# A change to a kernel

A Trainium2 kernel in raw Bass. Each change is traced through the code before it is run; then its result is given, and at the end why.

## The inputs

From the reference program:

~~~python
kernel_name = 'mk_metaformer_d1_conv_nchw256_r4_e2d788'
_drawn_inputs = setup_inputs
def setup_inputs(seed: int=0):
    np.random.seed(seed)
    _w = jnp.asarray
    def _rec_inputs():
        import jax
        import jax.numpy as jnp
        _gk = jax.random.key(seed)
        x = -0.000125 + 0.9999 * jax.random.normal(jax.random.fold_in(_gk, 1), (32, 64, 16, 16), jnp.float32)
        return x
    x = _rec_inputs()
    def _L0_conv_setup():
        import jax, jax.numpy as jnp
        import numpy as np
        _E2M1_GRID = np.array([0.0, 0.5, 1.0, 1.5, 2.0, 3.0, 4.0, 6.0], dtype=np.float32)
        _E2M1_MIDS = np.array([0.25, 0.75, 1.25, 1.75, 2.5, 3.5, 5.0], dtype=np.float32)
        _BLOCK = 16
        def fake_quant_nvfp4(t):
            shape = t.shape
            v = t.reshape(-1, _BLOCK)
            amax = jnp.max(jnp.abs(v), axis=-1, keepdims=True)
            exp = jnp.ceil(jnp.log2(jnp.maximum(amax, jnp.float32(1e-30)) / 6.0))
            scale = jnp.where(amax > 0, jnp.exp2(exp), jnp.float32(1.0))
            u = v / scale
            a = jnp.abs(u)
            grid = jnp.asarray(_E2M1_GRID, dtype=t.dtype)
            mids = jnp.asarray(_E2M1_MIDS, dtype=t.dtype)
            idx = jnp.digitize(a, mids)
            q = jnp.sign(u) * grid[idx]
            return (q * scale).reshape(shape)
        key = jax.random.key(seed)
        kx, kw = jax.random.split(key)
        x = jax.random.normal(kx, (32, 64, 16, 16), dtype=jnp.float32)
        w = jax.random.normal(kw, (64, 64, 3, 3), dtype=jnp.float32) * 0.05
        return {'x': x, 'w': w}
    _L0_conv_all = _L0_conv_setup()
    _L0_conv_in = {k: v for k, v in _L0_conv_all.items() if k in ('w',)}
    del _L0_conv_all
    def _L0_ffn_setup():
        import jax, jax.numpy as jnp
        import numpy as np
        B, T, D, H, E = (16, 1024, 64, 128, 8)
        key = jax.random.key(seed)
        ks = jax.random.split(key, 5)
        x = jax.random.normal(ks[0], (B, T, D), dtype=jnp.float32)
        gate_w = jax.random.normal(ks[1], (D, E), dtype=jnp.float32) * 0.02
        gate_b = jnp.zeros((E,), dtype=jnp.float32)
        W1 = jax.random.normal(ks[2], (E, D, H), dtype=jnp.float32) * 0.02
        b1 = jnp.zeros((E, H), dtype=jnp.float32)
        W2 = jax.random.normal(ks[3], (E, H, D), dtype=jnp.float32) * 0.02
        b2 = jnp.zeros((E, D), dtype=jnp.float32)
        return {'x': x, 'gate_w': gate_w, 'gate_b': gate_b, 'W1': W1, 'b1': b1, 'W2': W2, 'b2': b2}
    _L0_ffn_all = _L0_ffn_setup()
    _L0_ffn_in = {k: v for k, v in _L0_ffn_all.items() if k in ('gate_w', 'gate_b', 'W1', 'b1', 'W2', 'b2')}
    del _L0_ffn_all
    return {'x': x, 'L0_conv_w': _L0_conv_in['w'], 'L0_ffn_gate_w': _L0_ffn_in['gate_w'], 'L0_ffn_gate_b': _L0_ffn_in['gate_b'], 'L0_ffn_W1': _L0_ffn_in['W1'], 'L0_ffn_b1': _L0_ffn_in['b1'], 'L0_ffn_W2': _L0_ffn_in['W2'], 'L0_ffn_b2': _L0_ffn_in['b2']}
def setup_inputs(seed=0):
    import zlib
    import numpy as np
    out = dict(_drawn_inputs(seed))
    spreads = {'L0_ffn_gate_b': (0.0, 0.666), 'L0_ffn_b1': (0.0, 0.8), 'L0_ffn_b2': (0.0, 0.592)}
    factors = {'L0_ffn_gate_w': 5.115, 'L0_ffn_W1': 8.0, 'L0_ffn_W2': 8.0}
    for name, (base, spread) in spreads.items():
        noise = np.random.default_rng([zlib.crc32(name.encode()), seed]).standard_normal(out[name].shape)
        drawn = base * np.exp(spread * noise) if base else spread * noise
        out[name] = jnp.asarray(drawn.astype(out[name].dtype))
    for name, factor in factors.items():
        out[name] = (out[name] * factor).astype(out[name].dtype)
    return out
~~~

## The kernel

This version passes the check below. Parts that the changes do not touch are left out, as marked.

~~~python
import concourse.bass as bass
from concourse import mybir
from contextlib import ExitStack
IMAGES, CH, SIDE = 32, 64, 16
PIX = SIDE * SIDE
EXPERTS, HIDDEN = 8, 128
TAPS = 9
PAIRS = IMAGES // 2
NCH = 8
COLS = PAIRS * PIX
W = COLS // NCH
TILES = W // 128
GROUPS = 2 * TILES
CTOK = GROUPS * 128
BLK = 16
PAD = SIDE + 2
HALF_IN = CH // 2
# ... lines 18 to 25 stand in the diff
SIGN_BIT = -0x80000000
ABS_MASK = 0x7FFFFFFF
MAGIC = 1.5 * 2.0 ** 22
ONE_BITS_2 = 0x7F000000
BELOW_4_3 = 1.33333325386047363281
AMAX_FLOOR = 1e-30
WSCALE = 2.0 ** 13
E2M1_MIDS = (5.0, 3.5, 2.5, 1.75, 1.25, 0.75, 0.25)
def program(nc, x, conv_w, gate_w, gate_b, W1, b1, W2, b2, out):
    fp32, fp16, bf16 = mybir.dt.float32, mybir.dt.float16, mybir.dt.bfloat16
    i32, u32 = mybir.dt.int32, mybir.dt.uint32
    ALU, ACT, AX = mybir.AluOpType, mybir.ActivationFunctionType, mybir.AxisListType
    ds = bass.ds
    x_d = x.rearrange("(q r) c h w -> (r c) q (h w)", r=2)
    out_d = out.rearrange("(q r) c h w -> (r c) q (h w)", r=2)
# ... lines 41 to 46 stand in the diff
        def sb(name, shape, dt=fp32):
            return ctx.enter_context(nc.sbuf_tensor(name, shape, dt))
        def sem(name):
            return ctx.enter_context(nc.semaphore(name))
# ... lines 51 to 57 stand in the diff
        xT = sb("xT", [128, NCH * CTOK], fp16)
        ssum = sb("ssum", [128, NCH, GROUPS])
# ... lines 60 to 70 left out
        sel2 = sb("sel2", [128, GROUPS, EXPERTS])
        sel = sb("sel", [128, GROUPS, EXPERTS])
# ... lines 73 to 82 stand in the diff
        stack_id = sb("stack_id", [128, CH], bf16)
        iota_i = sb("iota_i", [128, GROUPS, EXPERTS], i32)
        iota_e = sb("iota_e", [128, GROUPS, EXPERTS])
        eps1 = sb("eps1", [128, 1])
# ... lines 87 to 93 stand in the diff
        w_amax = sb("w_amax", [128, EXPERTS + 1])
        w_gmax = sb("w_gmax", [128, EXPERTS + 1])
        w_pow = sb("w_pow", [128, EXPERTS + 1])
# ... lines 97 to 105 stand in the diff
        CWN = HALF_IN * TAPS
        cw_u, cw_a, cw_n, cw_m = (scratch[:, 2 * NW + k * CWN:2 * NW + (k + 1) * CWN] for k in range(4))
        cw_steps = scratch[:, 2 * NW + 4 * CWN:2 * NW + 11 * CWN].rearrange("p (k n) -> p k n", k=7)
        BLKS = W // BLK
        amax, bscale = (scratch[:, (6 + k) * NW:(6 + k) * NW + NCH * BLKS].rearrange("p (c b) -> p c b", c=NCH)
# ... lines 111 to 114 left out
        cw_scale = sb("cw_scale", [128, WBLK])
# ... lines 116 to 128 stand in the diff
        border_zero = sem("border_zero")
        w_amax_ready = sem("w_amax_ready")
        w_gmax_ready = sem("w_gmax_ready")
        w_inv_ready = sem("w_inv_ready")
# ... lines 133 to 138 left out
        cw_level_ready = sem("cw_level_ready")
# ... lines 140 to 147 stand in the diff
        ss1 = sem("ss1")
        std1 = sem("std1")
# ... lines 150 to 155 stand in the diff
        exponent_ready = sem("exponent_ready")
        magic_ready = sem("magic_ready")
# ... lines 158 to 164 stand in the diff
        std2 = sem("std2")
        rstd2 = sem("rstd2")
        xn2_ready = sem("xn2_ready")
        xh_ready = sem("xh_ready")
# ... lines 169 to 172 left out
        z_ready = sem("z_ready")
        exp_ready = sem("exp_ready")
# ... lines 175 to 190 stand in the diff
            held = []
            for k, (_, v) in enumerate(waits):
                if not isinstance(v, int):
                    if (eng.engine, k) not in turn:
                        turn[eng.engine, k] = eng.alloc_register(f"count{k}")
                    eng.reg_mov(turn[eng.engine, k], v)
                    v = turn[eng.engine, k]
                held.append(v)
            eng.wait_ge(const_ready, 5)
            for (s, _), v in zip(waits, held):
                eng.wait_ge(s, v)
        def bank(b, n=W):
            return ps[:, ds(b * W, n)]
# ... lines 204 to 206 left out
        def _(sp):
# ... lines 208 to 240 stand in the diff
            def link(ins):
                count[0] += 1
                ins.then_inc(pool_link, 1)
                pool.wait_ge(pool_link, count[0])
# ... lines 245 to 250 left out
            pool.affine_select(out=center[:, :], in_=center[:, :], fill=1.0 - 1.0 / CH, **diag).then_inc(const_ready, 1)
            pool.affine_select(out=identf[:, :], in_=identf[:, :], fill=1.0, **diag).then_inc(const_ready, 1)
# ... lines 253 to 256 left out
            pool.affine_select(out=stack_id[:, :], in_=stack_id[:, :], fill=1.0, compare_op=ALU.not_equal,
                               base=-CH, pattern=[[-1, CH]], channel_multiplier=1).then_inc(const_ready, 1)
            pool.memset(eps1[:, :], LN1_EPS)
            pool.memset(eps2[:, :], LN2_EPS)
            link(pool.iota(iota_i[:, :, :], pattern=[[0, GROUPS], [1, EXPERTS]], base=0, channel_multiplier=0))
# ... lines 262 to 267 stand in the diff
            link(last)
            pool.wait_ge(w_amax_ready, 1)
            pool.partition_all_reduce(w_gmax[:, :], w_amax[:, :], 128, bass.bass_isa.ReduceOp.max).then_inc(w_gmax_ready, 1)
            link(pool.tensor_tensor(cw_steps[:, 0:3, :], cw_steps[:, 0:3, :], cw_steps[:, 3:6, :], ALU.add))
# ... lines 272 to 278 stand in the diff
                               w_inv[:, 0:EXPERTS].unsqueeze(2).to_broadcast([128, EXPERTS, HIDDEN]), ALU.mult)
            pool.tensor_tensor(w_sc[:, NW:NW + EXPERTS], w_raw[:, NW:NW + EXPERTS],
# ... lines 281 to 319 stand in the diff
            def deviation(c, summed, eps, ready):
                act.wait_ge(summed, c + 1)
                act.activation(std[:, ds(c, 1), :], ssum[:, ds(c, 1), :], ACT.Sqrt, bias=eps[:, 0:1],
                               scale=1.0 / CH).then_inc(ready, 1)
# ... lines 324 to 326 left out
            with act.Fori(1, NCH) as c:
# ... lines 328 to 337 stand in the diff
                lanes = slice(r * CH, (r + 1) * CH)
# ... lines 339 to 344 stand in the diff
                               xn[:, ds(c * W, W)].rearrange("p (t r c) -> p t r c", r=2, c=CH), ACT.Copy).then_inc(xh_ready, 1)
            def take_xT(c):
                act.wait_ge(hlT_ready, c + 1)
                act.activation(xT[:, ds(c * CTOK, CTOK)], ps[:, :].bitcast(fp16)[:, ds(c * CTOK, CTOK)], ACT.Copy).then_inc(xT_ready, 1)
            def exponential(c):
                act.wait_ge(z_ready, c + 1)
                act.activation(ex[:, ds(c, 1), :, :], ex[:, ds(c, 1), :, :], ACT.Exp).then_inc(exp_ready, 1)
            for step in range(NCH + 6):
# ... lines 353 to 358 left out
                if 0 <= step - 5 < NCH:
# ... lines 360 to 385 stand in the diff
            base = [0]
            def link(ins, stand=False):
                count[0] += 1
                ins.then_inc(dve_link, 1)
                if stand:
# ... lines 391 to 403 stand in the diff
            link(dve.tensor_reduce(cw_max[:, :], blocks(cw), AX.X, ALU.max, apply_absolute_value=True))
            link(dve.tensor_scalar(cw_max[:, :], cw_max[:, :], AMAX_FLOOR, BELOW_4_3, ALU.max, ALU.mult))
# ... lines 406 to 408 left out
            link(dve.tensor_scalar(cw_inv[:, :], cw_inv[:, :], 4.0, None, ALU.mult))
            link(dve.tensor_tensor(blocks(cw_u), blocks(cw), wide(cw_inv), ALU.mult))
# ... lines 411 to 423 stand in the diff
                dve.wait_ge(squared, c + 1)
                dve.tensor_reduce(ssum[:, ds(c, 1), :].rearrange("p z g -> p (z g)"),
                                  by_group(work[:, ds(c * W, W)]), AX.X, ALU.add).then_inc(summed, 1)
            def invert(c, deviations, inverted):
                dve.wait_ge(deviations, c + 1)
                dve.reciprocal(rstd[:, ds(c, 1), :], std[:, ds(c, 1), :]).then_inc(inverted, 1)
            def normalise(c, inverted, ready):
                dve.wait_ge(inverted, c + 1)
                dve.tensor_tensor(by_group(xn[:, ds(c * W, W)]), by_group(bank(c)), wide_groups(rstd, c),
                                  ALU.mult).then_inc(ready, 1)
            def layernorm(squared, summed, deviations, inverted, ready):
                reduce_squares(0, squared, summed)
# ... lines 436 to 455 stand in the diff
            dve.wait_ge(cwx_zero, 1)
            for half in range(2):
                lanes = slice(half * CH, (half + 1) * CH)
                for r in range(2):
# ... lines 460 to 471 stand in the diff
                dve.tensor_scalar(amax[:, ds(c, 1), :], amax[:, ds(c, 1), :], AMAX_FLOOR, BELOW_4_3 * 2.0 ** 20,
                                  ALU.max, ALU.mult).then_inc(block_bound, 1)
            def block_magics(c):
                dve.wait_ge(block_bound, c + 1)
                dve.tensor_scalar(bscale[:, ds(c, 1), :].bitcast(i32), amax[:, ds(c, 1), :].bitcast(i32), EXP_MASK, MANT_TOP,
                                  ALU.bitwise_and, ALU.bitwise_or).then_inc(block_magic, 1)
            def magics(c):
                dve.wait_ge(block_magic, c + 1)
                dve.wait_ge(exponent_ready, c + 1)
                m = blk(xn[:, ds(c * W, W)])
                dve.scalar_tensor_tensor(m, m, MAGIC, bscale[:, ds(c, 1), :].rearrange("p z b -> p (z b)").unsqueeze(2).to_broadcast([128, BLKS, BLK]),
# ... lines 483 to 489 stand in the diff
            block_magics(0)
# ... lines 491 to 501 left out
            bias(NCH - 2)
# ... lines 503 to 512 stand in the diff
                dve.wait_ge(logits_done, c + 1)
                l = logit[:, ds(c, 1), :, :].rearrange("p z g e -> p (z g) e")
# ... lines 515 to 519 left out
                dve.tensor_tensor(ex[:, ds(c, 1), :, :].rearrange("p z g e -> p (z g) e"), l,
                                  m.unsqueeze(2).to_broadcast([128, GROUPS, EXPERTS]), ALU.subtract).then_inc(z_ready, 1)
            for c in range(3):
                shifted_logits(c)
            def route_copy(c):
                link(dve.tensor_copy(lcur[:, :, :], logit[:, ds(c, 1), :, :].rearrange("p z g e -> p (z g) e")), stand=True)
            def route_max(groups):
                for g in groups:
                    last = dve.max(top[:, g, :], lcur[:, g, :])
                link(last, stand=True)
            def route_index(groups):
                for g in groups:
                    last = dve.max_index(topi[:, g, :], top[:, g, :], lcur[:, g, :])
                link(last)
# ... lines 534 to 536 left out
            def route_sum(c):
                dve.wait_ge(exp_ready, c + 1)
                dve.tensor_reduce(esum[:, :], ex_of(c), AX.X, ALU.add)
            def route_select():
                dve.tensor_tensor(sel1[:, :, :], iota_e[:, :, :], wide_e(topi[:, :, 0:1]), ALU.is_equal)
                link(dve.tensor_tensor(sel2[:, :, :], iota_e[:, :, :], wide_e(topi[:, :, 1:2]), ALU.is_equal))
            def route_gates(c):
                dve.reciprocal(rsum[:, :], esum[:, :])
                link(dve.tensor_tensor(sel[:, :, :], sel1[:, :, :], sel2[:, :, :], ALU.add))
                link(dve.tensor_tensor(picked[:, :, :], ex_of(c), sel[:, :, :], ALU.mult))
                if not (isinstance(c, int) and c == 0):
# ... lines 548 to 584 stand in the diff
            route_index(range(GROUPS))
            shifted_logits(4)
            route_sum(0)
            route_select()
# ... lines 589 to 607 stand in the diff
            def center_chunk(c, src, done):
                for t in range(TILES):
                    col = c * W + t * 128
                    last = pe.matmul(ps[:, col:col + 128], src[:, col:col + 128], center[:, :], start=True, stop=True)
                last.then_inc(done, 1)
# ... lines 613 to 615 left out
            for c in range(NCH):
                if c == NCH - 2:
                    pe.wait_ge(xn1_ready, NCH)
                    pe.wait_ge(cwx_ready, 1)
                    for k in range(TAPS):
                        last = pe.matmul(ps[:, CWT + k * CH:CWT + (k + 1) * CH],
# ... lines 622 to 631 stand in the diff
                    last = pe.transpose(ps[:, col:col + 128], xn[:, col:col + 128], identf[:, :])
                last.then_inc(xnT_ready, 1)
            with pe.Fori(0, NCH) as c:
                pe.wait_ge(q_ready, c + 1)
                for k in range(TAPS):
                    last = pe.matmul(bank(c), cw_bd[:, k, :, :].rearrange("p r o -> p (r o)"),
                                     qpad[:, ds(2 * c, 2), k // 3:k // 3 + SIDE, k % 3:k % 3 + SIDE],
# ... lines 639 to 645 stand in the diff
                for g in range(GROUPS):
                    col = c * CTOK + g * 128
                    last = pe.transpose(ps[:, :].bitcast(fp16)[:, col:col + 128],
                                        hl[:, c, g, :, :].rearrange("p z c -> p (z c)"), identh[:, :])
                last.then_inc(hlT_ready, 1)
            def logits(c):
# ... lines 652 to 657 left out
                last.then_inc(logits_done, 1)
# ... lines 659 to 662 left out
                    logits(c - 2)
# ... lines 664 to 721 stand in the diff
    import numpy as np
# ... lines 723 to 735 left out
~~~

## The check

Each version is built for the chip and then run in the instruction-level simulator with its race detector on. The run must end, and the outputs must be finite and agree with the reference within bounds. A version can fail by a data race, a semaphore race, a deadlock, NaN or inf, wrong values, a read of memory that it has not written, or a refusal by the build. The simulator fills memory that was never written with NaN and refuses most reads of bytes that still belong to an earlier tile.

## Change 1, to the kernel above

~~~diff
--- before.py
+++ after.py
@@ -18,8 +18,7 @@
 WBLK = HALF_IN * TAPS // BLK
 LN1_EPS, LN2_EPS = 1e-6, 1e-5
 UNITS = EXPERTS
-P_RING = 4
-H_PAIR = [0, 1, 2, 0, 1, 2, 0, 1]
+H_RING = 4
 G2_LAG = 2
 EXP_MASK = 0x7F800000
 MANT_TOP = 0x00400000
@@ -41,6 +40,7 @@
     cw_d = conv_w.rearrange("o (f i) a b -> f o (i a b)", f=2)
     W1_d = W1.rearrange("e d h -> d e h")
     W2_d = W2.rearrange("e h d -> h e d")
+    rows = nc.dram_tensor("gate_rows", [NCH, EXPERTS * GROUPS, 128], mybir.dt.float32, kind="Internal").ap()
     row_of = lambda v: v.rearrange("(a n) -> a n", a=1)
     ctx = ExitStack()
     with ctx:
@@ -51,7 +51,7 @@
         x_sb = sb("x_sb", [128, COLS])
         x2 = sb("x2", [128, COLS])
         work = sb("work", [128, COLS])
-        p_sb = work[:, :].rearrange("p (k n) -> p k n", k=P_RING)
+        h_sb = work[:, :].rearrange("p (k n) -> p k n", k=H_RING)
         xn = sb("xn", [128, COLS])
         qpad = sb("qpad", [128, PAIRS, PAD, PAD], bf16)
         hl = sb("hl", [128, NCH, GROUPS, 2, CH], fp16)
@@ -73,10 +73,8 @@
         picked = sb("picked", [128, GROUPS, EXPERTS])
         gate = sb("gate", [128, EXPERTS, GROUPS])
         gateT = sb("gateT", [EXPERTS * GROUPS, 128])
-        gate8 = sb("gate8", [128, CTOK])
-        grow = sb("grow", [1, EXPERTS * CTOK])
-        gbc = sb("gbc", [128, EXPERTS, CTOK])
-        o_sb = sb("o_sb", [128, 2, W])
+        gbc = sb("gbc", [128, 2, EXPERTS, W])
+        y_sb = sb("y_sb", [128, H_RING, W])
         center = sb("center", [128, 128])
         identf = sb("identf", [128, 128])
         identh = sb("identh", [128, 128], fp16)
@@ -87,7 +85,7 @@
         eps2 = sb("eps2", [128, 1])
         NW = EXPERTS * HIDDEN
         w_raw = sb("w_raw", [128, NW + EXPERTS])
-        scratch = gbc[:, :, :].rearrange("p e n -> p (e n)")
+        scratch = gbc[:, :, :, :].rearrange("p s e n -> p (s e n)")
         w_sc = scratch[:, 0:NW + EXPERTS]
         w_hi = sb("w_hi", [128, NW + EXPERTS], fp16)
         w_lo = sb("w_lo", [128, NW + EXPERTS], fp16)
@@ -97,9 +95,9 @@
         w_inv = sb("w_inv", [128, EXPERTS + 1])
         w_back = sb("w_back", [128, EXPERTS + 1])
         w2_sb = sb("w2_sb", [128, EXPERTS, CH])
-        b1_raw = sb("b1_raw", [EXPERTS, HIDDEN])
-        b1_sb = sb("b1_sb", [128, EXPERTS])
-        b2_sb = sb("b2_sb", [128, CH])
+        bias_raw = sb("bias_raw", [EXPERTS, HIDDEN + 2 * CH])
+        bias_sb = sb("bias_sb", [128, 2 * EXPERTS])
+        b1_sb, b2_sb = bias_sb[:, 0:EXPERTS], bias_sb[:, EXPERTS:2 * EXPERTS]
         gb_row = sb("gb_row", [1, EXPERTS])
         gb_sb = sb("gb_sb", [128, EXPERTS])
         cw = sb("cw", [128, HALF_IN * TAPS])
@@ -116,13 +114,12 @@
         cw_x = sb("cw_x", [128, TAPS, 2, 2, HALF_IN], bf16)
         cw_bd = sb("cw_bd", [128, TAPS, 2, CH], bf16)
         ps = ctx.enter_context(nc.psum_tensor("ps", [128, 8 * W], fp32))
-        ACC, SPARE = 6, 7
+        Y, SPARE = 4, 6
         CWT = (NCH - 2) * W
-        B1T = NCH * W - 128
+        BT = NCH * W - 128
         x_in = [sem(f"x_in{c}") for c in range(NCH)]
         w_in = sem("w_in")
         cw_in = sem("cw_in")
-        w2_in = sem("w2_in")
         b_in = sem("b_in")
         const_ready = sem("const_ready")
         pool_link = sem("pool_link")
@@ -140,8 +137,8 @@
         cwx_ready = sem("cwx_ready")
         cwT_ready = sem("cwT_ready")
         cwbd_ready = sem("cwbd_ready")
-        b1T_ready = sem("b1T_ready")
-        b1_ready = sem("b1_ready")
+        bT_ready = sem("bT_ready")
+        bias_ready = sem("bias_ready")
         dve_link = sem("dve_link")
         cent1 = sem("cent1")
         sq1 = sem("sq1")
@@ -150,6 +147,7 @@
         rstd1 = sem("rstd1")
         xn1_ready = sem("xn1_ready")
         xnT_ready = sem("xnT_ready")
+        v_ready = sem("v_ready")
         block_max = sem("block_max")
         block_bound = sem("block_bound")
         block_magic = sem("block_magic")
@@ -158,7 +156,9 @@
         biased_ready = sem("biased_ready")
         q_ready = sem("q_ready")
         conv_done = sem("conv_done")
+        conv_taken = sem("conv_taken")
         x2_ready = sem("x2_ready")
+        x2_last = sem("x2_last")
         cent2 = sem("cent2")
         sq2 = sem("sq2")
         ss2 = sem("ss2")
@@ -175,16 +175,14 @@
         gate_ready = sem("gate_ready")
         gateT_done = sem("gateT_done")
         gateT_ready = sem("gateT_ready")
-        gate8_zero = sem("gate8_zero")
-        grow_in = sem("grow_in")
-        gate8_in = sem("gate8_in")
-        gbc_ready = sem("gbc_ready")
+        rows_out = sem("rows_out")
+        gbc_in = [[sem(f"gbc_in{s}{h}") for h in range(2)] for s in range(2)]
         g1_done = sem("g1_done")
         gelu_done = sem("gelu_done")
-        p_ready = sem("p_ready")
         g2_done = sem("g2_done")
-        o_ready = sem("o_ready")
-        o_stored = [sem("o_stored0"), sem("o_stored1")]
+        weighted = sem("weighted")
+        added = sem("added")
+        out_stored = sem("out_stored")
         block = ctx.enter_context(nc.Block())
         turn = {}
         def wait_alone(eng, *waits):
@@ -208,33 +206,42 @@
             for c in range(NCH):
                 sp.dma_start(x_sb[:, c * W:(c + 1) * W].rearrange("p (q n) -> p q n", n=PIX),
                              x_d[:, 2 * c:2 * c + 2, :]).then_inc(x_in[c], 16)
-            def gate_rows(c):
-                wait_alone(sp, (gateT_ready, c + 1))
-                if not (isinstance(c, int) and c == 0):
-                    wait_alone(sp, (gbc_ready, UNITS * c))
-                sp.dma_start(grow[0:1, :], gateT[:, :]).then_inc(grow_in, 16)
-                if not (isinstance(c, int) and c == 0):
-                    wait_alone(sp, (g2_done, UNITS * (c - 1) + 1))
-                sp.dma_start(gate8[0:EXPERTS, :], gateT[:, :]).then_inc(gate8_in, 16)
-            def store(c, slot):
-                wait_alone(sp, (o_ready, c + 1))
-                sp.dma_start(out_d[:, ds(2 * c, 2), :],
-                             o_sb[:, slot, :].rearrange("p (q n) -> p q n", n=PIX)).then_inc(o_stored[slot], 16)
-            sp.dma_start(b1_raw[:, :], b1).then_inc(b_in, 16)
+            for half in range(2):
+                sp.dma_start(w_raw[half * CH:(half + 1) * CH, 0:NW].rearrange("p (e h) -> p e h", e=EXPERTS),
+                             W1_d).then_inc(w_in, 16)
+                sp.dma_start(w_raw[half * CH:(half + 1) * CH, NW:NW + EXPERTS], gate_w).then_inc(w_in, 16)
+            sp.dma_start(bias_raw[:, 0:HIDDEN], b1).then_inc(b_in, 16)
+            for r in range(2):
+                sp.dma_start(bias_raw[:, HIDDEN + r * CH:HIDDEN + (r + 1) * CH], b2).then_inc(b_in, 16)
             sp.dma_start(gb_row[0:1, :], row_of(gate_b)).then_inc(b_in, 16)
             sp.dma_start(w2_sb[:, :, :], W2_d).then_inc(b_in, 16)
-            sp.wait_ge(gate8_zero, 2)
-            sp.dma_start(b2_sb[0:EXPERTS, :], b2).then_inc(b_in, 16)
-            gate_rows(0)
-            gate_rows(1)
+            def spread_gates(c, slot):
+                wait_alone(sp, (gateT_ready, c + 1))
+                sp.dma_start(rows[ds(c, 1), :, :].rearrange("z k n -> (z k) n"), gateT[:, :]).then_inc(rows_out, 16)
+                if isinstance(c, int) and c < 2:
+                    wait_alone(sp, (rows_out, 16 * (c + 1)))
+                else:
+                    wait_alone(sp, (rows_out, 16 * (c + 1)), (weighted, UNITS * (c - 1)))
+                for h in range(2):
+                    experts = slice(h * EXPERTS // 2, (h + 1) * EXPERTS // 2)
+                    for r in range(2):
+                        row = rows[ds(c, 1), :, :].rearrange("z (e r t) n -> (z r) e (t n)", e=EXPERTS, r=2)
+                        sp.dma_start(gbc[r * CH:(r + 1) * CH, slot, experts, :],
+                                     row[r, experts, :].partition_broadcast(CH)).then_inc(gbc_in[slot][h], 16)
+            def store(c):
+                wait_alone(sp, (added, UNITS * (c + 1)))
+                sp.dma_start(out_d[:, ds(2 * c, 2), :],
+                             x2[:, ds(c * W, W)].rearrange("p (q n) -> p q n", n=PIX)).then_inc(out_stored, 16)
+            spread_gates(0, 0)
+            spread_gates(1, 1)
             with sp.Fori(0, (NCH - 2) // 2) as i:
                 for s in range(2):
-                    store(2 * i + s, s)
-                    gate_rows(2 * i + s + 2)
-            store(NCH - 2, 0)
-            store(NCH - 1, 1)
-            for s in range(2):
-                sp.wait_ge(o_stored[s], 16 * (NCH // 2))
+                    spread_gates(2 * i + s + 2, s)
+                    store(2 * i + s)
+            store(NCH - 2)
+            store(NCH - 1)
+            sp.wait_ge(out_stored, 16 * NCH)
+            sp.wait_ge(rows_out, 16 * NCH)
         @block.gpsimd
         def _(pool):
             count = [0]
@@ -262,6 +269,7 @@
             pool.tensor_copy(iota_e[:, :, :], iota_i[:, :, :]).then_inc(const_ready, 1)
             pool.memset(cw_bd[:, :, :, :].rearrange("p a b c -> p (a b c)").bitcast(fp32), 0.0)
             pool.memset(cw_x[:, :, :, :, :].rearrange("p a b c d -> p (a b c d)").bitcast(fp32), 0.0).then_inc(cwx_zero, 1)
+            pool.memset(qpad[:, :, :, :].rearrange("p a b c -> p (a b c)").bitcast(fp32), 0.0).then_inc(border_zero, 1)
             pool.wait_ge(cw_abs_ready, 1)
             for k, (mid, step) in enumerate(zip(E2M1_MIDS, (4.0, 2.0, 2.0, 1.0, 1.0, 1.0, 1.0))):
                 last = pool.tensor_scalar(cw_steps[:, k, :], cw_a[:, :], mid, step, ALU.is_ge, ALU.mult)
@@ -272,7 +280,6 @@
             link(pool.tensor_tensor(cw_steps[:, 0, :], cw_steps[:, 0, :], cw_steps[:, 1, :], ALU.add))
             link(pool.tensor_tensor(cw_steps[:, 2, :], cw_steps[:, 2, :], cw_steps[:, 6, :], ALU.add))
             pool.tensor_tensor(cw_m[:, :], cw_steps[:, 0, :], cw_steps[:, 2, :], ALU.add).then_inc(cw_level_ready, 1)
-            pool.memset(qpad[:, :, :, :].rearrange("p a b c -> p (a b c)").bitcast(fp32), 0.0).then_inc(border_zero, 1)
             pool.wait_ge(w_inv_ready, 1)
             pool.tensor_tensor(w_sc[:, 0:NW].rearrange("p (e h) -> p e h", e=EXPERTS),
                                w_raw[:, 0:NW].rearrange("p (e h) -> p e h", e=EXPERTS),
@@ -281,39 +288,47 @@
                                w_inv[:, EXPERTS:EXPERTS + 1].to_broadcast([128, EXPERTS]), ALU.mult).then_inc(w_sc_ready, 1)
             pool.wait_ge(w_hi_ready, 1)
             pool.tensor_tensor(w_lo[:, :], w_sc[:, :], w_hi[:, :], ALU.subtract).then_inc(w_lo_ready, 1)
-            pool.wait_ge(b_in, 64)
+            pool.wait_ge(b_in, 80)
             pool.partition_broadcast(gb_sb[:, :], gb_row[0:1, :], 128).then_inc(gb_ready, 1)
             pool.wait_ge(border_zero, 1)
-            with pool.Fori(0, NCH) as c:
-                pool.wait_ge(biased_ready, c + 1)
+            def quantised(c):
+                wait_alone(pool, (biased_ready, c + 1))
                 pool.tensor_tensor(qpad[:, ds(2 * c, 2), 1:SIDE + 1, 1:SIDE + 1],
                                    work[:, ds(c * W, W)].rearrange("p (q h w) -> p q h w", q=2, h=SIDE),
                                    xn[:, ds(c * W, W)].rearrange("p (q h w) -> p q h w", q=2, h=SIDE),
                                    ALU.subtract).then_inc(q_ready, 1)
+            def residual(c):
+                wait_alone(pool, (conv_taken, c + 1))
+                pool.tensor_tensor(x2[:, ds(c * W, W)], x2[:, ds(c * W, W)], x_sb[:, ds(c * W, W)], ALU.add).then_inc(x2_ready, 1)
+            quantised(0)
+            quantised(1)
+            with pool.Fori(2, NCH) as c:
+                quantised(c)
+                residual(c - 2)
+            residual(NCH - 2)
             with pool.Fori(0, NCH) as c:
-                pool.wait_ge(xh_ready, c + 1)
+                wait_alone(pool, (xh_ready, c + 1))
                 pool.tensor_tensor(hl[:, ds(c, 1), :, 1, :].rearrange("p z (r t) c -> p (z t) r c", r=2),
                                    xn[:, ds(c * W, W)].rearrange("p (t r c) -> p t r c", r=2, c=CH),
                                    hl[:, ds(c, 1), :, 0, :].rearrange("p z (r t) c -> p (z t) r c", r=2),
                                    ALU.subtract).then_inc(xl_ready, 1)
-            def broadcast_gates(c):
-                pool.wait_ge(grow_in, 16 * (c + 1))
-                for e in range(EXPERTS):
-                    if not (isinstance(c, int) and c == 0):
-                        wait_alone(pool, (p_ready, UNITS * (c - 1) + e + 1))
-                    pool.partition_broadcast(gbc[:, e, :], grow[0:1, e * CTOK:(e + 1) * CTOK], 128).then_inc(gbc_ready, 1)
-            broadcast_gates(0)
+            def add_unit(c, u):
+                n = UNITS * c + u
+                if isinstance(n, int) and n == 0:
+                    wait_alone(pool, (weighted, n + 1))
+                else:
+                    wait_alone(pool, (weighted, n + 1), (added, n))
+                pool.tensor_tensor(x2[:, ds(c * W, W)], x2[:, ds(c * W, W)], y_sb[:, u % H_RING, :],
+                                   ALU.add).then_inc(added, 1)
+            for u in range(UNITS):
+                add_unit(0, u)
             with pool.Fori(1, NCH) as c:
-                broadcast_gates(c)
+                for u in range(UNITS):
+                    add_unit(c, u)
         @block.scalar
         def _(act):
             for half in range(2):
                 act.dma_start(cw[half * CH:(half + 1) * CH, :], cw_d[half, :, :]).then_inc(cw_in, 16)
-            for half in range(2):
-                act.dma_start(w_raw[half * CH:(half + 1) * CH, 0:NW].rearrange("p (e h) -> p e h", e=EXPERTS),
-                              W1_d).then_inc(w_in, 16)
-            for half in range(2):
-                act.dma_start(w_raw[half * CH:(half + 1) * CH, NW:NW + EXPERTS], gate_w).then_inc(w_in, 16)
             def square(c, centered, squared):
                 act.wait_ge(centered, c + 1)
                 act.activation(work[:, ds(c * W, W)], bank(c), ACT.Square).then_inc(squared, 1)
@@ -328,10 +343,15 @@
                 square(c, cent1, sq1)
                 deviation(c - 1, ss1, eps1, std1)
             deviation(NCH - 1, ss1, eps1, std1)
+            def take_v(c):
+                act.wait_ge(xnT_ready, c + 1)
+                act.activation(work[:, ds(c * W, W)], bank(c), ACT.Copy).then_inc(v_ready, 1)
+            for c in range(NCH - 2):
+                take_v(c)
             act.wait_ge(w_sc_ready, 1)
             act.activation(w_hi[:, :], w_sc[:, :], ACT.Copy).then_inc(w_hi_ready, 1)
-            act.wait_ge(b1T_ready, 1)
-            act.activation(b1_sb[:, :], ps[:, B1T:B1T + EXPERTS], ACT.Copy).then_inc(b1_ready, 1)
+            act.wait_ge(bT_ready, 1)
+            act.activation(bias_sb[:, :], ps[:, BT:BT + 2 * EXPERTS], ACT.Copy).then_inc(bias_ready, 1)
             act.wait_ge(cwT_ready, 1)
             act.wait_ge(cwx_zero, 1)
             for r in range(2):
@@ -339,6 +359,11 @@
                 last = act.activation(cw_bd[lanes, :, r, :],
                                       ps[lanes, CWT:CWT + TAPS * CH].rearrange("p (k o) -> p k o", k=TAPS), ACT.Copy)
                 last.then_inc(cwbd_ready, 1)
+            for c in range(NCH - 2, NCH):
+                take_v(c)
+            with act.Fori(0, NCH - 1) as c:
+                act.wait_ge(conv_done, c + 1)
+                act.activation(x2[:, ds(c * W, W)], bank(c), ACT.Copy).then_inc(conv_taken, 1)
             def high_half(c):
                 act.wait_ge(xn2_ready, c + 1)
                 act.activation(hl[:, ds(c, 1), :, 0, :].rearrange("p z (r t) c -> p (z t) r c", r=2),
@@ -360,26 +385,30 @@
                     take_xT(step - 5)
                 if step >= NCH + 2:
                     exponential(step - NCH - 2)
+            def take_gateT(c, bank_at):
+                act.wait_ge(gateT_done, c + 1)
+                if not (isinstance(c, int) and c == 0):
+                    act.wait_ge(rows_out, 16 * c)
+                act.activation(gateT[:, :], ps[0:EXPERTS * GROUPS, bank_at * W:bank_at * W + 128],
+                               ACT.Copy).then_inc(gateT_ready, 1)
+            take_gateT(0, 0)
             for c in range(4, NCH):
                 exponential(c)
-            def take_gateT(c):
-                act.wait_ge(gateT_done, c + 1)
-                if not (isinstance(c, int) and c == 0):
-                    act.wait_ge(grow_in, 16 * c)
-                    act.wait_ge(gate8_in, 16 * c)
-                act.activation(gateT[:, :], ps[0:EXPERTS * GROUPS, SPARE * W:SPARE * W + 128], ACT.Copy).then_inc(gateT_ready, 1)
-            def gelus(c, last=False):
+            def gelus(c, gates=True):
                 for u in range(UNITS):
-                    act.wait_ge(g1_done, UNITS * c + u + 1)
-                    h = bank(2 * H_PAIR[u], 2 * W)
-                    act.activation(h, h, ACT.Gelu, bias=b1_sb[:, u:u + 1], scale=w_back[:, u:u + 1]).then_inc(gelu_done, 1)
-                    if u == 6 and not last:
-                        take_gateT(c + 1)
-            take_gateT(0)
+                    n = UNITS * c + u
+                    act.wait_ge(g1_done, n + 1)
+                    if not (isinstance(n, int) and n < H_RING):
+                        act.wait_ge(g2_done, n - H_RING + 1)
+                    act.activation(h_sb[:, u % H_RING, :], bank(2 * (u % 2), 2 * W), ACT.Gelu,
+                                   bias=b1_sb[:, u:u + 1], scale=w_back[:, u:u + 1]).then_inc(gelu_done, 1)
+                    if u == 2 and gates:
+                        take_gateT(c + 1, SPARE)
             act.activation(std[:, 0, 0:1], eps1[:, 0:1], ACT.Gelu)
-            with act.Fori(0, NCH - 1) as c:
+            gelus(0)
+            with act.Fori(1, NCH - 1) as c:
                 gelus(c)
-            gelus(NCH - 1, last=True)
+            gelus(NCH - 1, gates=False)
         @block.vector
         def _(dve):
             count = [0]
@@ -391,13 +420,6 @@
                     wait_alone(dve, (dve_link, base[0] + count[0]))
                 else:
                     dve.wait_ge(dve_link, base[0] + count[0])
-            def loop(first, last, per, body):
-                start = count[0]
-                with dve.Fori(first, last) as c:
-                    base[0], count[0] = (c - first) * per + start, 0
-                    body(c)
-                    assert count[0] == per, count[0]
-                base[0], count[0] = 0, start + per * (last - first)
             dve.wait_ge(cw_in, 32)
             blocks = lambda t: t[:, :].rearrange("p (b k) -> p b k", k=BLK)
             wide = lambda t: t[:, :].unsqueeze(2).to_broadcast([128, WBLK, BLK])
@@ -411,13 +433,6 @@
             dve.tensor_scalar(cw_a[:, :].bitcast(i32), cw_u[:, :].bitcast(i32), ABS_MASK, None,
                               ALU.bitwise_and).then_inc(cw_abs_ready, 1)
             dve.tensor_scalar(cw_u[:, :].bitcast(i32), cw_u[:, :].bitcast(i32), SIGN_BIT, None, ALU.bitwise_and)
-            dve.wait_ge(w_in, 64)
-            dve.tensor_reduce(w_amax[:, 0:EXPERTS], w_raw[:, 0:NW].rearrange("p (e h) -> p e h", e=EXPERTS), AX.X,
-                              ALU.max, apply_absolute_value=True)
-            dve.tensor_reduce(w_amax[:, EXPERTS:EXPERTS + 1], w_raw[:, NW:NW + EXPERTS], AX.X,
-                              ALU.max, apply_absolute_value=True).then_inc(w_amax_ready, 1)
-            dve.memset(gate8[:, :], 0.0).then_inc(gate8_zero, 1)
-            dve.memset(b2_sb[:, :], 0.0).then_inc(gate8_zero, 1)
             def wide_groups(t, c):
                 return t[:, ds(c, 1), :].rearrange("p z g -> p (z g)").unsqueeze(2).to_broadcast([128, GROUPS, CH])
             def reduce_squares(c, squared, summed):
@@ -436,20 +451,18 @@
                 reduce_squares(1, squared, summed)
                 invert(0, deviations, inverted)
                 with dve.Fori(2, NCH) as c:
-                    normalise(c - 2, inverted, ready)
                     reduce_squares(c, squared, summed)
                     invert(c - 1, deviations, inverted)
+                    normalise(c - 2, inverted, ready)
+                invert(NCH - 1, deviations, inverted)
                 normalise(NCH - 2, inverted, ready)
-                invert(NCH - 1, deviations, inverted)
                 normalise(NCH - 1, inverted, ready)
             layernorm(sq1, ss1, std1, rstd1, xn1_ready)
-            dve.wait_ge(w_gmax_ready, 1)
-            link(dve.tensor_scalar(w_gmax[:, :], w_gmax[:, :], AMAX_FLOOR, None, ALU.max))
-            link(dve.tensor_scalar(w_pow[:, :].bitcast(i32), w_gmax[:, :].bitcast(i32), EXP_MASK, None, ALU.bitwise_and))
-            link(dve.tensor_scalar(w_inv[:, :].bitcast(i32), w_pow[:, :].bitcast(i32), -1.0, float(ONE_BITS_2), ALU.mult, ALU.add))
-            dve.tensor_scalar(w_back[:, :], w_pow[:, :], 1.0 / WSCALE, None, ALU.mult)
-            link(dve.tensor_scalar(w_inv[:, :], w_inv[:, :], WSCALE, None, ALU.mult))
-            dve.engine_nop().then_inc(w_inv_ready, 1)
+            dve.wait_ge(w_in, 64)
+            dve.tensor_reduce(w_amax[:, 0:EXPERTS], w_raw[:, 0:NW].rearrange("p (e h) -> p e h", e=EXPERTS), AX.X,
+                              ALU.max, apply_absolute_value=True)
+            dve.tensor_reduce(w_amax[:, EXPERTS:EXPERTS + 1], w_raw[:, NW:NW + EXPERTS], AX.X,
+                              ALU.max, apply_absolute_value=True).then_inc(w_amax_ready, 1)
             dve.wait_ge(cw_level_ready, 1)
             link(dve.tensor_tensor(blocks(cw_a), blocks(cw_m), wide(cw_scale), ALU.mult))
             link(dve.tensor_tensor(cw_n[:, :].bitcast(i32), cw_a[:, :].bitcast(i32), cw_u[:, :].bitcast(i32), ALU.bitwise_or))
@@ -460,12 +473,19 @@
                     last = dve.tensor_copy(cw_x[lanes, :, r, half, :],
                                            cw_n[lanes, :].rearrange("p (i k) -> p k i", k=TAPS))
             last.then_inc(cwx_ready, 1)
+            dve.wait_ge(w_gmax_ready, 1)
+            link(dve.tensor_scalar(w_gmax[:, :], w_gmax[:, :], AMAX_FLOOR, None, ALU.max))
+            link(dve.tensor_scalar(w_pow[:, :].bitcast(i32), w_gmax[:, :].bitcast(i32), EXP_MASK, None, ALU.bitwise_and))
+            link(dve.tensor_scalar(w_inv[:, :].bitcast(i32), w_pow[:, :].bitcast(i32), -1.0, float(ONE_BITS_2), ALU.mult, ALU.add))
+            dve.tensor_scalar(w_back[:, :], w_pow[:, :], 1.0 / WSCALE, None, ALU.mult)
+            link(dve.tensor_scalar(w_inv[:, :], w_inv[:, :], WSCALE, None, ALU.mult))
+            dve.engine_nop().then_inc(w_inv_ready, 1)
             blk = lambda a: a.rearrange("p (b k) -> p b k", k=BLK)
             def block_maxima(c):
-                dve.wait_ge(xnT_ready, c + 1)
-                dve.tensor_reduce(amax[:, ds(c, 1), :].rearrange("p z b -> p (z b)"), blk(bank(c)), AX.X, ALU.max, apply_absolute_value=True).then_inc(block_max, 1)
+                dve.wait_ge(v_ready, c + 1)
+                dve.tensor_reduce(amax[:, ds(c, 1), :].rearrange("p z b -> p (z b)"), blk(work[:, ds(c * W, W)]), AX.X, ALU.max, apply_absolute_value=True).then_inc(block_max, 1)
             def exponents(c):
-                dve.tensor_scalar(xn[:, ds(c * W, W)].bitcast(i32), bank(c).bitcast(i32), EXP_MASK, None,
+                dve.tensor_scalar(xn[:, ds(c * W, W)].bitcast(i32), work[:, ds(c * W, W)].bitcast(i32), EXP_MASK, None,
                                   ALU.bitwise_and).then_inc(exponent_ready, 1)
             def block_bounds(c):
                 dve.wait_ge(block_max, c + 1)
@@ -483,7 +503,7 @@
                                          ALU.mult, ALU.max).then_inc(magic_ready, 1)
             def bias(c):
                 dve.wait_ge(magic_ready, c + 1)
-                dve.tensor_tensor(work[:, ds(c * W, W)], bank(c), xn[:, ds(c * W, W)], ALU.add).then_inc(biased_ready, 1)
+                dve.tensor_tensor(work[:, ds(c * W, W)], work[:, ds(c * W, W)], xn[:, ds(c * W, W)], ALU.add).then_inc(biased_ready, 1)
             block_maxima(0)
             exponents(0)
             block_bounds(0)
@@ -503,10 +523,8 @@
             block_magics(NCH - 1)
             magics(NCH - 1)
             bias(NCH - 1)
-            def residual(c):
-                dve.wait_ge(conv_done, c + 1)
-                dve.tensor_tensor(x2[:, ds(c * W, W)], bank(c), x_sb[:, ds(c * W, W)], ALU.add).then_inc(x2_ready, 1)
-            loop(0, NCH, 0, residual)
+            dve.wait_ge(conv_done, NCH)
+            dve.tensor_tensor(x2[:, (NCH - 1) * W:], bank(NCH - 1), x_sb[:, (NCH - 1) * W:], ALU.add).then_inc(x2_last, 1)
             layernorm(sq2, ss2, std2, rstd2, xn2_ready)
             dve.wait_ge(gb_ready, 1)
             def shifted_logits(c):
@@ -548,37 +566,29 @@
                     dve.wait_ge(gateT_done, c)
                 dve.tensor_tensor(gate[:, :, :].rearrange("p e g -> p g e"), picked[:, :, :],
                                   wide_e(rsum[:, :].unsqueeze(2)), ALU.mult).then_inc(gate_ready, 1)
-            def weigh(c, u):
+            def weigh(c, u, slot, times):
                 n = UNITS * c + u
-                dve.wait_ge(gelu_done, n + 1)
-                dve.wait_ge(gbc_ready, n + 1)
-                if not (isinstance(n, int) and n < P_RING):
-                    dve.wait_ge(g2_done, n - P_RING + 1)
-                dve.tensor_tensor(p_sb[:, u % P_RING, :], bank(2 * H_PAIR[u], 2 * W), gbc[:, u, :],
-                                  ALU.mult).then_inc(p_ready, 1)
-            def finish(c, slot, stored):
-                dve.wait_ge(g2_done, UNITS * (c + 1))
-                if stored is not None:
-                    dve.wait_ge(o_stored[slot], stored)
-                dve.tensor_tensor(o_sb[:, slot, :], bank(ACC), x2[:, ds(c * W, W)], ALU.add).then_inc(o_ready, 1)
-            def ffn(c, slot_before, stored, route=True, first=False):
+                dve.wait_ge(g2_done, n + 1)
+                if u % (EXPERTS // 2) == 0:
+                    dve.wait_ge(gbc_in[slot][u // (EXPERTS // 2)], 32 * times)
+                if not (isinstance(n, int) and n < H_RING):
+                    dve.wait_ge(added, n - H_RING + 1)
+                dve.scalar_tensor_tensor(y_sb[:, u % H_RING, :], bank(Y + u % 2), b2_sb[:, u:u + 1],
+                                         gbc[:, slot, u, :], ALU.add, ALU.mult).then_inc(weighted, 1)
+            def ffn(c, slot, times, route=True):
                 for u in range(UNITS):
-                    weigh(c, u)
-                    if u == G2_LAG - 1 and not first:
-                        finish(c - 1, slot_before, stored)
+                    weigh(c, u, slot, times)
                     if route and u == 0:
-                        route_copy(c + 1)
-                        route_sum(c + 1)
+                        route_copy(c + 2)
+                        route_sum(c + 2)
                     if route and u == 1:
-                        route_max(range(GROUPS // 2))
+                        route_max(range(GROUPS))
                     if route and u == 2:
-                        route_max(range(GROUPS // 2, GROUPS))
+                        route_index(range(GROUPS))
                     if route and u == 3:
-                        route_index(range(GROUPS))
+                        route_select()
                     if route and u == 4:
-                        route_select()
-                    if route and u == 5:
-                        route_gates(c + 1)
+                        route_gates(c + 2)
             route_copy(0)
             route_max(range(GROUPS))
             shifted_logits(3)
@@ -589,19 +599,24 @@
             route_gates(0)
             for c in range(5, NCH):
                 shifted_logits(c)
-            PER = 7
-            ffn(0, None, None, first=True)
-            ffn(1, 0, None)
-            ffn(2, 1, None)
+            route_copy(1)
+            route_max(range(GROUPS))
+            route_index(range(GROUPS))
+            route_sum(1)
+            route_select()
+            route_gates(1)
+            PER = 6
+            ffn(0, 0, 1)
+            ffn(1, 1, 1)
             start = count[0]
             with dve.Fori(1, (NCH - 2) // 2) as i:
                 base[0], count[0] = (i - 1) * (2 * PER) + start, 0
                 for s in range(2):
-                    ffn(2 * i + 1 + s, s, 16 * i)
+                    ffn(2 * i + s, s, i + 1)
                 assert count[0] == 2 * PER, count[0]
             base[0], count[0] = 0, start + 2 * PER * ((NCH - 2) // 2 - 1)
-            ffn(NCH - 1, 0, 16 * (NCH // 2 - 1), route=False)
-            finish(NCH - 1, 1, 16 * (NCH // 2 - 1))
+            for s in range(2):
+                ffn(NCH - 2 + s, s, NCH // 2, route=False)
         @block.tensor
         def _(pe):
             pe.wait_ge(const_ready, 5)
@@ -622,10 +637,13 @@
                                          cw_x[:, k, :, :, :].rearrange("p a b c -> p (a b c)"), stack_id[:, :],
                                          start=True, stop=True)
                     last.then_inc(cwT_ready, 1)
-                    pe.wait_ge(b_in, 64)
-                    pe.transpose(ps[:, B1T:B1T + EXPERTS], b1_raw[:, :], identf[0:EXPERTS, 0:EXPERTS]).then_inc(b1T_ready, 1)
+                    pe.wait_ge(b_in, 80)
+                    for k in range(2):
+                        last = pe.transpose(ps[:, BT + k * EXPERTS:BT + (k + 1) * EXPERTS],
+                                            bias_raw[:, k * HIDDEN:(k + 1) * HIDDEN], identf[0:EXPERTS, 0:EXPERTS])
+                    last.then_inc(bT_ready, 1)
                     pe.wait_ge(cwbd_ready, 2)
-                    pe.wait_ge(b1_ready, 1)
+                    pe.wait_ge(bias_ready, 1)
                 pe.wait_ge(xn1_ready, c + 1)
                 for t in range(TILES):
                     col = c * W + t * 128
@@ -639,7 +657,10 @@
                                      start=(k == 0), stop=(k == TAPS - 1))
                 last.then_inc(conv_done, 1)
             for c in range(NCH):
-                pe.wait_ge(x2_ready, c + 1)
+                if c < NCH - 1:
+                    pe.wait_ge(x2_ready, c + 1)
+                else:
+                    pe.wait_ge(x2_last, 1)
                 center_chunk(c, x2, cent2)
             def transpose_halves(c):
                 pe.wait_ge(xl_ready, c + 1)
@@ -664,58 +685,51 @@
             logits(NCH - 2)
             logits(NCH - 1)
             def transpose_gates(c):
-                if isinstance(c, int) and c == 0:
-                    pe.wait_ge(gate_ready, 1)
-                    pe.wait_ge(z_ready, NCH)
+                if isinstance(c, int) and c <= 1:
+                    pe.wait_ge(gate_ready, c + 1)
+                    pe.wait_ge(z_ready, SPARE + 1 if c else 1)
                 else:
                     wait_alone(pe, (gate_ready, c + 1), (gateT_ready, c))
-                pe.transpose(ps[0:EXPERTS * GROUPS, SPARE * W:SPARE * W + 128],
+                at = 0 if isinstance(c, int) and c == 0 else SPARE * W
+                pe.transpose(ps[0:EXPERTS * GROUPS, at:at + 128],
                              gate[:, :, :].rearrange("p e g -> p (e g)"), identf[:, :]).then_inc(gateT_done, 1)
             def first_product(c, u):
-                if isinstance(c, int) and c == 0:
-                    if u < 3:
-                        pe.wait_ge(z_ready, 2 * (u + 1))
-                    else:
-                        pe.wait_ge(p_ready, u - 2)
-                elif u < 2:
-                    pe.wait_ge(p_ready, UNITS * c - 1 + u)
-                elif u > 2:
-                    pe.wait_ge(p_ready, UNITS * c + u - 2)
+                n = UNITS * c + u
+                if isinstance(n, int) and n < 2:
+                    pe.wait_ge(z_ready, 2 * (u + 1))
+                    pe.wait_ge(gateT_ready, 1)
+                else:
+                    pe.wait_ge(gelu_done, n - 1)
                 for w_half in (w_hi, w_lo):
                     for r in range(2):
-                        last = pe.matmul(bank(2 * H_PAIR[u] + r), w_half[:, u * HIDDEN:(u + 1) * HIDDEN],
+                        last = pe.matmul(bank(2 * (u % 2) + r), w_half[:, u * HIDDEN:(u + 1) * HIDDEN],
                                          xT[:, ds(c * CTOK + r * W, W)], start=(w_half is w_hi), stop=(w_half is w_lo))
                 last.then_inc(g1_done, 1)
             def second_product(c, u):
-                if u == 0:
-                    pe.wait_ge(gate8_in, 16 * (c + 1))
-                    if not (isinstance(c, int) and c == 0):
-                        pe.wait_ge(o_ready, c)
-                    if isinstance(c, int) and c == 0:
-                        pe.wait_ge(z_ready, ACC + 1)
-                    for r in range(2):
-                        pe.matmul(ps[r * CH:(r + 1) * CH, ACC * W:(ACC + 1) * W], b2_sb[:, :], gate8[:, r * W:(r + 1) * W],
-                                  start=True, stop=False)
-                pe.wait_ge(p_ready, UNITS * c + u + 1)
+                n = UNITS * c + u
+                pe.wait_ge(gelu_done, n + 1)
+                if isinstance(n, int) and n < 2:
+                    pe.wait_ge(z_ready, Y + u + 1)
+                else:
+                    pe.wait_ge(weighted, n - 1)
                 for r in range(2):
-                    last = pe.matmul(ps[r * CH:(r + 1) * CH, ACC * W:(ACC + 1) * W], w2_sb[:, u, :],
-                                     p_sb[:, u % P_RING, r * W:(r + 1) * W], start=False, stop=(u == UNITS - 1))
+                    last = pe.matmul(ps[r * CH:(r + 1) * CH, (Y + u % 2) * W:(Y + u % 2 + 1) * W], w2_sb[:, u, :],
+                                     h_sb[:, u % H_RING, r * W:(r + 1) * W], start=True, stop=True)
                 last.then_inc(g2_done, 1)
-            def ffn(c, route=True, first=False):
+            def ffn(c, gates=True, first=False):
                 for u in range(UNITS):
                     first_product(c, u)
-                    if first and u == 0:
-                        transpose_gates(0)
                     if u >= G2_LAG:
                         second_product(c, u - G2_LAG)
                     elif not first:
                         second_product(c - 1, u - G2_LAG + UNITS)
-                    if u == 6 and route:
+                    if u == 1 and gates:
                         transpose_gates(c + 1)
+            transpose_gates(0)
             ffn(0, first=True)
             with pe.Fori(1, NCH - 1) as c:
                 ffn(c)
-            ffn(NCH - 1, route=False)
+            ffn(NCH - 1, gates=False)
             for u in range(UNITS - G2_LAG, UNITS):
                 second_product(NCH - 1, u)
 def kernel(x, L0_conv_w, L0_ffn_gate_w, L0_ffn_gate_b, L0_ffn_W1, L0_ffn_b1, L0_ffn_W2, L0_ffn_b2):
~~~

### Trace

1. Hunks, in order.
- Constants: `H_RING = 4` replaces `P_RING` and `H_PAIR`.
- DRAM scratch `rows` [8, 64, 128].
- `h_sb` is `work` as 4×1024. `gbc` becomes [128,2,8,512]; `y_sb` is new; `gate8`, `grow`, `o_sb` go.
- `bias_raw`/`bias_sb` hold b1 and b2; PSUM names are `Y`=4, `SPARE`=6, `BT`.
- New semaphores: `v_ready`, `conv_taken`, `x2_last`, `rows_out`, `gbc_in`, `weighted`, `added`, `out_stored`.
- SP: weight loads, `spread_gates`, `store` from `x2`.
- Pool: earlier qpad memset, `residual`, `add_unit`.
- ACT: `take_v`, conv copies, `take_gateT` in two banks, gelu into `h_sb`.
- DVE: layernorm order, weight scaling moved, blocks read `work`, `weigh` from PSUM, routing two chunks ahead.
- PE: bias transposes, new product waits, one closed accumulation per expert.

2. Space and aliases. W=512, GROUPS=8, CTOK=1024, NW=1024. `gbc` keeps 8192 floats per partition; `y_sb` adds 8 KiB while `grow` (32 KiB) and `gate8` and `o_sb` (4 KiB each) go, so SBUF shrinks. `scratch` is used up to 7*1024+256=7424 of 8192.

3. Does the first `gbc` DMA overwrite live scratch? `spread_gates(0)` waits `gateT_ready` 1, which follows DVE's `gate_ready` 1. DVE's last bscale read was `magics(7)`, and `bias(7)` waited `magic_ready`. ACT's read of `w_sc` ends at `w_hi_ready`, before Pool's `w_lo`. The PE wait on `w_lo_ready` before the logits is in lines left out; its need is unchanged by the diff.

4. Input semaphores. `b_in`: b1, b2 twice, gate_b, W2 give 80, as both waiters ask. `w_in`: four DMAs give 64. `bias_raw[:, 128:256]` is b2 twice, so its transpose puts b2 on partitions r*64+channel. BT=3968 and CWT ends at 3648: no overlap. Both touch bank 7, yet ACT reads only after `bT_ready`, which follows those PE writes, and PE then waits `bias_ready` 1 and `cwbd_ready` 2.

5. Start-up cycles? DVE now issues layernorm 1, then `w_amax_ready`, then waits `cw_level_ready`. Pool waits `w_amax_ready` before the cw sums, so amax comes first on both sides. DVE then gives `cwx_ready`, waits `w_gmax_ready` (already issued by Pool) and gives `w_inv_ready`. ACT meanwhile does `take_v` 0..5, needing only PE transposes 0..5, then waits `w_sc_ready`. PE at c=6 waits cwx, cwbd and bias, all reached. No cycle.

6. Layernorm order. Trip c=2: reduce(2), invert(1), normalise(0). For pass 1, ACT runs square(c), deviation(c-1), so square(2) and deviation(1) need only ss1 up to 2. The tail invert(7), normalise(6), normalise(7) has `inverted` 7 and 8. In pass 2, normalise(j) now needs square(j+2) and deviation(j+1); the step at which ACT calls `high_half` is in lines 353 to 358, left out, so this cannot be fully checked.

7. V in `work`. `take_v(c)` overwrites squares; ACT had waited ss1 8 in `deviation(7)`, so DVE's reads are over. `block_maxima(c)` waits `v_ready`; `exponents(c)` follows it on DVE. `xn` is overwritten after PE read it, via `xnT_ready` and `v_ready`. `bias(c)` updates `work` in place, elementwise, after `magic_ready`.

8. Residual. ACT copies banks 0..6, Pool adds `x_sb`: 0..5 in the loop, 6 after it, seven increments. PE waits `x2_ready` c+1 for c<7 and `x2_last` for 7, which DVE gives after `conv_done` 8. Each bank is recentred only after its reader finished. Could Pool stall at `residual(0)` before `quantised(3)`? It needs conv 0 and ACT past `take_v(7)`; neither needs `quantised(3)`. Closed.

9. Gate transposes. Chunk 0 goes to bank 0 after z_ready 1; `first_product` 0 and 1 wait `gateT_ready` 1. Chunk 1 goes to bank 6 after z_ready 7; chunk c≥2 waits `gateT_ready` c. DVE reaches z 8 and `gate_ready` 2 before `ffn(0)`, needing only `gateT_done` 1. ACT's exponentials 4..7 follow `take_gateT(0)`, and DVE needs only exp 1 and 2 by then.

10. SP. Each row write is waited at 16*(c+1) before the next is issued, so no other DMA fills that count. ACT rewrites `gateT` only after `rows_out` 16*c. Each `gbc_in[s][h]` gets two DMAs, 32 per visit. The Trainium skill's DMA page warns about shared semaphores in flight; the wait here is for the full total, and the next visit waits `weighted` 8*(c-1), meaning chunk c-2 was consumed. Group order (r t) gives row r its 512 columns, matching `h_sb[..., r*W:]` into partitions r*64. The size-1 `z` folds as in the `hl` expressions.

11. Rings. Gelu n waits `g2_done` n-3, freeing slot n%4. First product n waits `gelu_done` n-1, freeing its bank pair. Second product n waits `weighted` n-1, freeing bank 4+n%2; n=0,1 wait z_ready 5,6. Weigh n waits `added` n-3. Pool add n waits `weighted` n+1 and `added` n. For n=4 these are 1, 3, 3, 1, and 5 with 4. `weigh` has one PSUM tensor; Pool touches only SBUF. The Trainium skill's PSUM page forbids two engines on one bank and quadrant; these waits separate them.

12. Is there a steady cycle? Middle, c=3: PE at u=1 has issued second product (2,7), then waits `gate_ready` 5. DVE gives that in `ffn(2)` after weigh 20, needing `g2_done` 21, already issued. ACT's `take_gateT(4)` needs `rows_out` 64: SP passes `spread_gates(2)` (weighted 8) and `store(0)` (added 8), then writes row 3 on `gateT_ready` 4. `route_gates(4)` needs `gateT_done` 4, given at PE `ffn(2)` u=1. Nothing points forward.

13. Counts. Links per routed ffn: copy 1, max 1, index 1, select 1, gates 2 = 6 = PER. The loop i=1,2 covers chunks 2..5 and routes 4..7; `times` i+1 is 2,3, and chunks 6,7 use 4. The last store waits `added` 64, and `out_stored` 128 ends SP.

14. Arithmetic: sum of gate*(W2ᵀ·gelu+b2) added to x2 equals the old sum with b2 weighted by gates. Each second-product matmul has start and stop. `h_sb` overlays squares whose DVE readers ended before ACT's last deviation.

15. Forecast: no fault follows from the printed lines. The riskiest new access is the `gbc` slot refill from DRAM, closed by `(weighted, UNITS * (c - 1))` and the `rows_out` wait. What remains uncertain is the unseen `high_half` step and the builder's handling of the broadcast DMA. The version should pass.

Verdict before the run: it passes the check (chance of passing: 85 in 100).

### Result

The version passed the check.

## Why change 1 passed

A near version failed with a data race:

~~~text
PsumBankConflict: PSUM bank conflict (core 0): DVE READ(ps) and the earlier Activation READ(ps) both use PSUM bank 0, partitions 0-31, and nothing orders them: the earlier instruction is Activation instruction #20 and engine DVE is only synchronized with Activation instructions through #19.
Prior Instruction I-510 : ACT Activation wait:S[xnT_ready]>=1 out=[dt.float32@work_set:[[4096, 128], [1, 512]]] in=[dt.float32@ps_set:[[4096, 128], [1, 512]], 0, 1, 0] func=ActivationFunctionType.Copy  update:S[v_ready]++1
[cut]
~~~

From that version to this one:

~~~diff
--- before.py
+++ after.py
@@ -483,8 +483,7 @@
             blk = lambda a: a.rearrange("p (b k) -> p b k", k=BLK)
             def block_maxima(c):
-                dve.wait_ge(xnT_ready, c + 1)
-                dve.tensor_reduce(amax[:, ds(c, 1), :].rearrange("p z b -> p (z b)"), blk(bank(c)), AX.X, ALU.max, apply_absolute_value=True).then_inc(block_max, 1)
+                dve.wait_ge(v_ready, c + 1)
+                dve.tensor_reduce(amax[:, ds(c, 1), :].rearrange("p z b -> p (z b)"), blk(work[:, ds(c * W, W)]), AX.X, ALU.max, apply_absolute_value=True).then_inc(block_max, 1)
             def exponents(c):
-                dve.wait_ge(v_ready, c + 1)
                 dve.tensor_scalar(xn[:, ds(c * W, W)].bitcast(i32), work[:, ds(c * W, W)].bitcast(i32), EXP_MASK, None,
                                   ALU.bitwise_and).then_inc(exponent_ready, 1)
~~~

The easiest break is the new second reader of each transposed bank. ACT's `take_v(c)` waits `xnT_ready` and copies `bank(c)` into `work`. DVE used to be the only engine reading that bank after the transpose. If it still did so after `xnT_ready`, both engines would be released by the same PE increment, with no order between them.

The near version did that: its `block_maxima` waited `xnT_ready` and reduced `blk(bank(c))`. The message names a DVE read and the earlier Activation I-510, waiting `xnT_ready>=1`, on bank 0, partitions 0-31. The DVE instruction itself is cut from the print; it is likely `block_maxima(0)`, the removed line. DVE's wait on `v_ready` stood only in `exponents`, after the reduce.

Here `dve.wait_ge(v_ready, c + 1)` comes first and the reduce reads `blk(work[:, ds(c * W, W)])`. `exponents` and `bias` read `work` too, so DVE makes no PSUM read in these steps, and `v_ready` orders the SBUF read after ACT's write.

The deciding rule is in the message and in the Trainium skill's PSUM page: two engines on one bank and quadrant conflict, reads against reads included. The kernel before the change was protected because ACT had no `take_v`.

On a chip. No chip run of this version is shown, and a pass in the simulator leaves that open.

The trace in hindsight. The forecast was right. Step 7 decided the point the near version broke: it has `block_maxima(c)` waiting `v_ready` and reading V from `work`. It checked this as an SBUF order only and never named the shared PSUM bank; step 15 ranked the `gbc` refill as riskiest instead. The recounted values hold: 7424 of 8192, `BT` 3968, the n=4 waits 1, 3, 3, 1 and 5 with 4, PER 6, `added` 64. Steps 3 and 6 rested partly on left-out lines (`w_lo_ready`, the step of `high_half`), and step 15 left the broadcast DMA open; the pass settles these for build and simulator only.

To carry over. When a change adds a second engine that reads a PSUM bank, check every remaining reader of that bank: a wait on the shared producer orders neither reader against the other, and two reads of one bank and quadrant conflict.
